# Second-convolution weight product recast as seven block products interleaved with the main steps, plus weight-sign folding and a deeper x-load ring in the attention set-up

A Trainium2 kernel in Tile, reviewed for correctness before it was run.

## The reference

~~~python
import numpy as np
import jax
import jax.numpy as jnp
def _softmax(x, axis=-1):
    return jax.nn.softmax(x, axis=axis)
def _gelu(x):
    return jax.nn.gelu(x, approximate=True)
def _silu(x):
    return jax.nn.silu(x)
def _sigmoid(x):
    return jax.nn.sigmoid(x)
def _layernorm(x, axis=-1, eps=1e-5):
    m = jnp.mean(x, axis=axis, keepdims=True)
    v = jnp.var(x, axis=axis, keepdims=True)
    return (x - m) / jnp.sqrt(v + eps)
def _scatter_add(tgt, idx, src, axis=0):
    return tgt.at[idx].add(src)
def _segment_sum(src, seg, n):
    return jax.ops.segment_sum(src, seg, n)
kernel_name = 'mk_adj_preln_d2_adj_512_122af1'
def setup_inputs(seed: int = 0):
    np.random.seed(seed)
    _w = jnp.asarray
    def _rec_inputs():
        import jax
        import jax.numpy as jnp
        _gk = jax.random.key(seed)
        x = -0.0002928 + 1 * jax.random.normal(jax.random.fold_in(_gk, 1), (3327, 512), jnp.float32)
        _a = jax.random.bernoulli(jax.random.fold_in(_gk, 2), 0.00480914, (3327, 3327))
        _a = jnp.logical_or(_a, jnp.swapaxes(_a, -1, -2))
        _a = jnp.logical_or(_a, jnp.eye(3327, dtype=bool))
        _af = _a.astype(jnp.float32)
        _af = _af * jax.random.uniform(jax.random.fold_in(_gk, 3), (3327, 3327), jnp.float32, 0.05, 5.41998)
        adj = _af
        return x, adj
    x, adj = _rec_inputs()
    def _L0_gnn_setup():
        import jax, jax.numpy as jnp
        import numpy as np
        N = 8192
        D = 512
        key = jax.random.key(seed)
        ks = jax.random.split(key, 6)
        s = 1.0 / np.sqrt(D)
        return {'x': jax.random.normal(ks[0], (N, D), jnp.float32), 'spatial_encoding': jax.random.normal(ks[1], (N, N), jnp.float32), 'edge_encoding': jax.random.normal(ks[2], (N, N), jnp.float32), 'Wq': jax.random.normal(ks[3], (D, D), jnp.float32) * s, 'bq': jnp.zeros((D,), jnp.float32), 'Wk': jax.random.normal(ks[4], (D, D), jnp.float32) * s, 'bk': jnp.zeros((D,), jnp.float32), 'Wv': jax.random.normal(ks[5], (D, D), jnp.float32) * s, 'bv': jnp.zeros((D,), jnp.float32)}
    _L0_gnn_all = _L0_gnn_setup()
    _L0_gnn_in = {k: v for k, v in _L0_gnn_all.items() if k in ('Wq', 'bq', 'Wk', 'bk', 'Wv', 'bv', )}
    del _L0_gnn_all
    def _L1_gnn_setup():
        import jax, jax.numpy as jnp
        import numpy as np
        N = 4096
        D_IN = 512
        D_OUT = 512
        key = jax.random.key(seed)
        k1, k2, k3 = jax.random.split(key, 3)
        X = jax.random.normal(k1, (N, D_IN), dtype=jnp.float32)
        A = jax.random.uniform(k2, (N, N), dtype=jnp.float32)
        W = jax.random.normal(k3, (D_OUT, D_IN), dtype=jnp.float32) * (1.0 / np.sqrt(D_IN))
        return {'X': X, 'A': A, 'W': W}
    _L1_gnn_all = _L1_gnn_setup()
    _L1_gnn_in = {k: v for k, v in _L1_gnn_all.items() if k in ('W', )}
    del _L1_gnn_all
    return {
        "x": x,
        "adj": adj,
        "L0_gnn_Wq": _L0_gnn_in["Wq"],
        "L0_gnn_bq": _L0_gnn_in["bq"],
        "L0_gnn_Wk": _L0_gnn_in["Wk"],
        "L0_gnn_bk": _L0_gnn_in["bk"],
        "L0_gnn_Wv": _L0_gnn_in["Wv"],
        "L0_gnn_bv": _L0_gnn_in["bv"],
        "L1_gnn_W": _L1_gnn_in["W"],
    }
def reference(x, adj, L0_gnn_Wq, L0_gnn_bq, L0_gnn_Wk, L0_gnn_bk, L0_gnn_Wv, L0_gnn_bv, L1_gnn_W):
    import jax
    import jax.numpy as jnp
    def _L0_gnn_ref(x, spatial_encoding, edge_encoding, Wq, bq, Wk, bk, Wv, bv):
        import jax, jax.numpy as jnp
        import numpy as np
        N = 8192
        D = 512
        q = x @ Wq.T + bq
        k = x @ Wk.T + bk
        v = x @ Wv.T + bv
        scale = 1.0 / jnp.sqrt(jnp.asarray(q.shape[-1], q.dtype))
        a = q @ k.T * scale + spatial_encoding + edge_encoding
        attn = jax.nn.softmax(a, axis=-1)
        return attn @ v
    def _L1_gnn_ref(X, A, W):
        import jax, jax.numpy as jnp
        import numpy as np
        N = 4096
        D_IN = 512
        D_OUT = 512
        A2 = A + jnp.eye(A.shape[0], dtype=A.dtype)
        dscale = jnp.diagonal(A2) ** (-0.5)
        temp = A2 @ X @ W.T
        A_norm = dscale[:, None] * A2 * dscale[None, :]
        return jax.nn.relu(A_norm @ temp)
    h = jnp.maximum(_layernorm(x, axis=-1), 0.0)
    x = x + _L0_gnn_ref(h, adj, adj, L0_gnn_Wq, L0_gnn_bq, L0_gnn_Wk, L0_gnn_bk, L0_gnn_Wv, L0_gnn_bv)
    h = jnp.maximum(_layernorm(x, axis=-1), 0.0)
    x = x + _L1_gnn_ref(h, adj, L1_gnn_W)
    return x
~~~

## The kernel before

This version passed the check below.

Parts that the change does not touch are left out, as marked.

~~~python
import itertools
import math
from contextlib import ExitStack, contextmanager
import concourse.bass as bass
import concourse.tile as tile
from concourse import mybir
from concourse.masks import make_identity
from concourse._compat import with_exitstack
F32 = mybir.dt.float32
AF = mybir.ActivationFunctionType
ALU = mybir.AluOpType
AX = mybir.AxisListType
P = 128
BW = 512
EPS = 1e-5
LOWEST = -3.4028234e38
SMALL, LARGE, RATIO = 1e-20, 1e20, 1024.0
ORDER = ("p5", "p1", "p6", "p7", "p2", "p3", "p4")
B_OF = {"p1": "B11", "p2": "B21", "p3": "B22", "p4": "T4", "p5": "T1", "p6": "T2", "p7": "T3"}
A_OF = {"p1": "A11", "p2": "A12", "p3": "S4", "p4": "A22", "p5": "S1", "p6": "S2", "p7": "S3"}
SUMS = ("S3", "S1", "S2", "S4")
HALF = 13
PAIRS = 6
STRIPS = (0, 14)
HT = (7, 6)
H = tuple(n * P for n in HT)
Q = tuple(n * P // 2 for n in HT)
ROW = tuple(STRIPS[s] + y * HT[s] + k for y in range(2) for s in range(2) for k in range(HT[s]))
# ... lines 29 to 42 left out
):
    nc = tc.nc
    N = out.shape[0]
    NP, D = x.shape
    DC = D // P
    NT = NP // P
    scale = 1.0 / math.sqrt(D)
    E = D // 2
    def pieces(n):
        m = n - n % 16
        return [(0, m), (m, n)] if m and m < n else [(0, n)]
    def store(dst, src, n, queue=nc.gpsimd):
        for a, z in pieces(n):
            queue.dma_start(dst[a:z], src[a:z])
    arena = ctx.enter_context(tc.tile_pool(name="arena", bufs=1))
    banks = ctx.enter_context(tc.tile_pool(name="banks", bufs=1, space=bass.MemoryType.PSUM))
    def large(k, shape, name):
        return arena.tile(shape, F32, name=name, tag=f"large{k}")
    def mid(k, shape, name):
        return arena.tile(shape, F32, name=name, tag=f"mid{k}")
    def half(k, shape, name):
        return arena.tile(shape, F32, name=name, tag=f"half{k}")
    def bank(k, name):
        return banks.tile([P, BW], F32, name=name, tag=f"bank{k}")
    def ring(*slots):
        turn = itertools.cycle(slots)
        def take(shape, name):
# ... lines 70 to 73 left out
    def in_order(*engines):
# ... lines 75 to 79 left out
        for ins in traced[begin:]:
            if ins.engine in engines:
                if ins.engine in last:
                    tc.add_manual_dep(ins, last[ins.engine].name,
# ... lines 84 to 86 left out
    const = ctx.enter_context(tc.tile_pool(name="const", bufs=1))
    dram = ctx.enter_context(tc.tile_pool(name="dram", bufs=1, space=bass.MemoryType.DRAM))
    small = ctx.enter_context(tc.tile_pool(name="small", bufs=4))
    ident = const.tile([P, P], F32, name="ident")
    make_identity(nc, ident)
    mhalf = const.tile([P, 1], F32, name="mhalf")
    nc.vector.memset(mhalf, -0.5)
    ones = const.tile([P, 1], F32, name="ones")
    nc.vector.memset(ones, 1.0)
    pad = const.tile([P, 1], F32, name="pad")
    nc.vector.memset(pad, 0.0)
    if N < NP:
        nc.gpsimd.affine_select(pad, pad, pattern=[[0, 1]], compare_op=ALU.is_gt, fill=-1000.0,
                                base=N - (NT - 1) * P, channel_multiplier=-1)
    padding = const.tile([P, 1], F32, name="padding")
    nc.vector.tensor_scalar(padding, pad, -1e-3, None, op0=ALU.mult)
    bq_sb = const.tile([P, DC], F32, name="bq_sb")
    tot = const.tile([P, NT], F32, name="tot")
    E_AT = {"A12": 0, "A22": 1, "A11": 2, "S1": 3, "S3": 4, "S2": 5, "S4": 6}
    qd = dram.tile([P, DC, NP], F32, name="qd")
    pd = [[dram.tile([P, len(E_AT), H[s]], F32, name=f"p{s}_{t}") for t in range(HALF)] for s in range(2)]
    sumd = [[dram.tile([P, len(SUMS), H[s]], F32, name=f"sum{s}_{t}") for t in range(HALF)] for s in range(2)]
    totd = dram.tile([1, NP], F32, name="totd")
    x1d = [dram.tile([P, D], F32, name=f"x1d{i}") for i in range(NT)]
    rowd = [[dram.tile([P, D], F32, name=f"row{g}_{i}") for i in range(NT)] for g in range(3)]
    t2d = [[dram.tile([P, 4, P], F32, name=f"t2{g}_{t}") for t in range(PAIRS + 1)] for g in range(3)]
    def four_sums(o, g):
        nc.vector.tensor_add(o[:, 0:2], g[:, 0:4:3], g[:, 1:2].to_broadcast([P, 2, g.shape[-1]]))
        nc.vector.tensor_add(o[:, 2], o[:, 1], g[:, 0])
        nc.vector.tensor_add(o[:, 3], o[:, 2], g[:, 2])
    def four_differences(b):
        yield nc.vector.tensor_sub(b[4], b[0], b[1])
        yield nc.vector.tensor_add(b[5], b[3], b[4])
        yield nc.vector.tensor_sub(b[6], b[1], b[3])
        yield nc.vector.tensor_sub(b[7], b[2], b[5])
    def diagonal(a, r0, c0):
        lo, hi = max(r0, c0), min(r0 + P, c0 + a.shape[-1])
        return (slice(lo - c0, hi - c0), ident[:, lo - r0 : hi - r0]) if lo < hi else None
    def norm(src):
        st = small.tile([P, 6], F32, name="st")
        nc.vector.bn_stats(st, src)
        mv = small.tile([P, 2], F32, name="mv")
        nc.vector.bn_aggr(mv, st)
        ve = small.tile([P, 1], F32, name="ve")
        nc.vector.tensor_scalar(ve, mv[:, 1:2], EPS, None, op0=ALU.add)
        rstd = small.tile([P, 1], F32, name="rstd")
        nc.gpsimd.tensor_tensor(rstd, ve, mhalf, op=ALU.pow)
        def bias():
            nb = small.tile([P, 1], F32, name="nb")
            nc.vector.scalar_tensor_tensor(nb, mv[:, 0:1], -1.0, rstd, op0=ALU.mult, op1=ALU.mult)
            return nb
        return rstd, bias
    PACKS = ((0, 4), (4, 3), (7, 3), (10, 3))
    TURN = (1, 2, 0, 3)
    A = {"m1": 0, "p2": 1, "p4": 2, "p5": 3, "p6": 4, "p7": 5, "p3": 6}
    B = {"m1": 0, "p2": 2, "p3": 3, "p5": 4, "p6": 5, "p7": 6, "p4": 7}
    hp = [large(k, [P, 7, 2, n * P], f"hp{k}") for k, (_, n) in enumerate(PACKS)]
    def h_of(t, product, c):
        k = next(k for k, (a, n) in enumerate(PACKS) if a <= t < a + n)
        o = (t - PACKS[k][0]) * P
        return hp[k][:, A[product], c, o : o + P]
    def psum_ring(*ks):
        turn = itertools.cycle(ks)
        return lambda name: bank(next(turn), name)
    x_bank, y_bank, z_bank, tp_bank = psum_ring(0, 1), psum_ring(2, 3), psum_ring(4, 5), psum_ring(6, 7)
    class Chain:
        before = None
        def __init__(self, product, first, more, last):
            X, Y, Z = x_bank("X"), y_bank("Y"), z_bank("Z")
            product(Y, "m1", True)
            first(0, Y, -1)
            product(Z, "p5", True)
            first(3, Z, -1)
            product(X, "p2", True)
            more(0, X)
            product(Y, "p6", False)
            first(1, Y, -1)
            Chain.finish()
            product(Z, "p3", False)
            more(1, Z)
            product(Y, "p7", False)
            more(3, Y)
            def rest():
                product(Y, "p4", False)
                first(2, Y, 1)
                last()
            Chain.before = rest
        @staticmethod
        def finish():
            if Chain.before:
                Chain.before()
            Chain.before = None
    x_ring = ring(*((mid, k) for k in range(10, 15)), (half, 13), (half, 14))
    n_ring = ring(*((mid, k) for k in range(4)))
    def load_x(i, queue=nc.sync):
        xt = x_ring([P, D], "xt")
        queue.dma_start(xt, x[ROW[i] * P : (ROW[i] + 1) * P])
        return xt
    order = [(k, t + y * HALF) for k in TURN for t in range(PACKS[k][0], sum(PACKS[k])) for y in range(2)]
    def blocks(slots, name):
        return [b[:, k] for b in (half(j, [P, 2, 2, E], name) for j in slots) for k in range(2)]
    w_q, w_k = ([half(k, [P, 2, D], name) for k in slots] for name, slots in (("wq", (0, 1)), ("wk", (2, 3))))
    first = {}
    for c in range(DC):
        for w, src, queue in ((w_q, wq, nc.sync), (w_k, wk, nc.scalar)):
            queue.dma_start(w[c // 2][:, c % 2], src[c * P : (c + 1) * P])
        if c > 0:
            for (_, i), queue in zip(order[2 * c - 2 : 2 * c], (nc.sync, nc.scalar)):
                first[i] = load_x(i, queue)
    nc.sync.dma_start(bq_sb, bq)
    M = blocks(range(4, 8), "M")
    u = const.tile([P, DC], F32, name="u")
    zero = half(12, [P, P], "zero")
    nc.vector.memset(zero, 0.0)
    idle = bank(5, "idle")
    for _ in range(8):
        nc.tensor.matmul(idle[:, :P], zero, zero, start=True, stop=True)
    ps = [bank(k, "mm") for k in range(DC)]
    for c in range(DC):
        for r in range(DC):
            nc.tensor.matmul(ps[r], w_q[c // 2][:, c % 2, r * P : (r + 1) * P], w_k[c // 2][:, c % 2],
                             start=c == 0, stop=c == DC - 1)
    for r in range(DC):
        for z in range(2):
            nc.scalar.mul(M[2 * (r // 2) + z][:, r % 2], ps[r][:, z * E : (z + 1) * E], scale)
    for _ in four_differences(M):
        pass
    nc.scalar.mul(M[0], M[0], -1.0)
    def h_transposed(k):
        a, n = PACKS[k]
        for _, i in (o for o in order if o[0] == k):
            xt = first.pop(i) if i in first else load_x(i)
            rstd, bias = norm(xt)
            ht = n_ring([P, D], "ht")
            nc.scalar.activation(ht, xt, AF.Relu, bias=bias(), scale=rstd)
            nc.gpsimd.dma_start(rowd[0][ROW[i]], ht)
            pt = tp_bank("tp").rearrange("p (c e) -> p c e", c=DC)
            for c in range(DC):
                nc.tensor.transpose(pt[:, c], ht[:, c * P : (c + 1) * P], ident)
            w = slice((i % HALF - a) * P, (i % HALF - a + 1) * P)
            if i < HALF:
                nc.scalar.copy(hp[k][:, 0:2, :, w], pt.rearrange("p (a c) e -> p a c e", a=2))
            else:
                nc.scalar.copy(hp[k][:, 2, :, w], pt[:, 2:4])
                nc.vector.tensor_add(hp[k][:, 3, :, w], hp[k][:, 2, :, w], pt[:, 0:2])
# ... lines 232 to 234 left out
    def project_q(k):
        a, n = PACKS[k]
        w = n * P
        qs = [half(8 + j, [P, 2, BW], "qs") for j in range(4)]
        def chain(o):
            def product(ps, name, start):
                for c in range(2):
                    nc.tensor.matmul(ps[:, :w], M[B[name]][:, c, o * P : (o + 1) * P], hp[k][:, A[name], c],
                                     start=start and c == 0, stop=c == 1, skip_group_check=True)
            def first(j, ps, sign):
                d = 2 * (j % 2) + o
                nc.scalar.activation(qs[j][:, o, :w], ps[:, :w], AF.Identity, bias=u[:, d : d + 1], scale=float(sign))
            def more(j, ps):
                nc.vector.tensor_add(qs[j][:, o, :w], qs[j][:, o, :w], ps[:, :w])
            def last():
                if o == 1:
                    for j in range(4):
# ... lines 252 to 298 left out
    class Pair:
        def __init__(self, n, t):
            self.n, self.t = n, t
            self.s, self.q = groups[n]
            self.wd, self.c = Q[self.s], self.q * Q[self.s]
            self.g = adjacency(self.s, self.q, t)
        def to(self, dst):
            return dst[self.s][self.t][:, :, self.c : self.c + self.wd]
        def sum_of_adjacency(self, m):
# ... lines 308 to 317 left out
            if m == 1:
                nc.gpsimd.dma_start(self.to(sumd)[:, 0:2], self.o)
        def multiply(self, qt):
            wd, g = self.wd, self.g
            a = [g[0][:, 0], g[0][:, 1], g[1][:, 0], g[1][:, 1]]
            def product(ps, name, start):
                for k in range(2):
                    nc.tensor.matmul(ps[:, :wd], h_of(self.t, name, k), qt[B[name]][:, k], start=start and k == 0,
                                     stop=k == 1, skip_group_check=True)
            def first(n, ps, sign):
                nc.vector.scalar_tensor_tensor(a[n], a[n], 2.0, ps[:, :wd], op0=ALU.mult,
                                               op1=ALU.add if sign > 0 else ALU.subtract)
# ... lines 330 to 379 left out
    def beside_of(k):
        def on(j, what, *args):
            if 0 <= j < len(steps):
                getattr(pairs[j], what)(*args)
        def difference():
            if k < len(steps) and steps[k][1] >= 6:
                next(more_of, None)
# ... lines 387 to 425 left out
    ROLE = {"p1": 0, "p6": 2, "p7": 4, "p5": 6, "p2": 7, "p3": 1, "p4": 5, "p8": 3}
# ... lines 427 to 429 left out
    def judge():
        if N < NP:
            other = small.tile([P, 1], F32, name="other")
            nc.vector.tensor_sub(other, tot[:, NT - 2 : NT - 1], tot[:, NT - 1 :])
            nc.vector.scalar_tensor_tensor(tot[:, NT - 1 :], other, padding, tot[:, NT - 1 :], op0=ALU.mult, op1=ALU.add)
        within = small.tile([P, NT], F32, name="within")
        nc.vector.tensor_scalar(within, tot, SMALL, None, op0=ALU.is_ge)
        good = small.tile([P, NT], F32, name="good")
        nc.vector.scalar_tensor_tensor(good, tot, LARGE, within, op0=ALU.is_le, op1=ALU.mult)
        most = small.tile([P, 2], F32, name="most")
# ... lines 440 to 446 left out
    def judged():
        ps, one = verdict[0], small.tile([1, 4], F32, name="one")
        nc.vector.reduce_sum(one[:, 0:1], ps[:1, :NT], axis=AX.X)
        nc.vector.tensor_reduce(one[:, 1:2], ps[:1, P : 2 * P], axis=AX.X, op=ALU.max)
        nc.vector.tensor_reduce(one[:, 2:3], ps[:1, 2 * P : 3 * P], axis=AX.X, op=ALU.min)
        nc.vector.scalar_tensor_tensor(one[:, 3:4], one[:, 2:3], RATIO, one[:, 1:2], op0=ALU.mult, op1=ALU.is_ge)
        nc.vector.scalar_tensor_tensor(one[:, 3:4], one[:, 0:1], NT * P - 0.5, one[:, 3:4], op0=ALU.is_ge, op1=ALU.mult)
        nc.vector.tensor_scalar(bad, one[:, 3:4], 0.5, None, op0=ALU.is_lt)
    sd = const.tile([P, NT], F32, name="sd")
    rs = const.tile([P, NT], F32, name="rs")
    def weights(src):
        w = [half(k, [P, 2, D], "w") for k in (12, 13)]
        for c in range(DC):
            nc.sync.dma_start(w[c // 2][:, c % 2], src[c * P : (c + 1) * P])
        return [w[c // 2][:, c % 2] for c in range(DC)]
    mh = const.tile([P, NT], F32, name="mh")
    nc.vector.memset(mh, -0.5)
    dg = const.tile([P, NT], F32, name="dg")
    bvs = []
    def prepare():
        wv_w1.append(weights(wvT))
        bvs.append(half(11, [P, D], "bv_sb"))
        nc.sync.dma_start(bvs[0], bass.AP(tensor=bv.tensor, offset=bv.offset, ap=[[0, P], [1, D]]))
        LD = adjT.shape[1]
        with nc.allow_non_contiguous_dma(reason="the diagonal, once"):
            nc.sync.dma_start(dg, bass.AP(tensor=adjT.tensor, offset=adjT.offset, ap=[[LD + 1, P], [P * (LD + 1), NT]]))
    def prepared():
        nc.vector.reciprocal(rs, tot)
        nc.vector.tensor_scalar(dg, dg, 1.0, None, op0=ALU.add)
        nc.gpsimd.tensor_tensor(sd, dg, mh, op=ALU.pow)
    wv_w1 = []
    def other_weights():
        wv_w1.append(weights(w1T))
    parts = {}
    def view(k, j):
        if k not in parts:
            n = PACKS[k][1]
            parts[k] = large(k, [P, n, 4, Q[0]], f"part{k}")
        return parts[k][:, j]
    def turns(*views):
        turn = itertools.cycle(views)
        return lambda: view(*next(turn))
    a_ring = turns((0, 0), (0, 1), (0, 2), (0, 3), (1, 0))
    o_ring3 = turns((1, 1), (1, 2), (2, 0))
    b_ring = ring(*((half, k) for k in (0, 1, 2, 3, 8, 9, 10)))
    r_ring = ring(*((half, k) for k in (4, 5, 6, 7)))
    cts = {}
    def set_up():
        free = [view(k, j)[:, 2 * m : 2 * m + 2] for k, j in ((2, 2), (3, 0), (3, 1), (3, 2)) for m in range(2)]
        free = [f.rearrange("p a w -> p (a w)") for f in free] + [mid(k, [P, H[0]], f"ct{k}") for k in range(10)]
        for s in range(2):
            cts[s] = [[free.pop()[:, : H[s]] for d in range(DC)] for y in range(2)]
        cts["to"] = [free.pop() for k in range(2)]
    spare = [(mid, k) for k in range(10, 15)]
    job_ring = ring(*spare[2:], (half, 14))
    x_slots = [lambda k=k: view(2, 1).rearrange("p a w -> p (a w)")[:, k * D : (k + 1) * D] for k in range(3)]
    x_slots = itertools.cycle([*x_slots, lambda: mid(10, [P, D], "xt")])
    h_ring = ring((mid, 11))
    ts_ring = ring(*spare[:3])
    xr_ring = ring(*spare[:3], (half, 14))
    out_ring = ring((half, 12), (half, 13), *spare[3:])
    xr_last = ring(*((half, k) for k in (4, 5, 6)))
    out_last = ring((half, 12), (half, 13), *spare[2:], (half, 14))
    def left(g, s, what, t):
        js = [HALF - 1] if t is None else [t, t + PAIRS]
        a = a_ring().rearrange("p a w -> p (a w)")[:, : len(js) * H[s]].rearrange("p (k w) -> p k w", k=len(js))
        diagonals = []
        for k, j in enumerate(js):
            if g == 0:
                nc.sync.dma_start(a[:, k], pd[s][j][:, E_AT[what], :])
                continue
            if what in SUMS:
                nc.sync.dma_start(a[:, k], sumd[s][j][:, SUMS.index(what), :])
                continue
            y, z = int(what[1]) - 1, int(what[2]) - 1
            r0, c0 = ROW[z * HALF + j] * P, STRIPS[s] * P + y * H[s]
            nc.sync.dma_start(a[:, k], adjT[r0 : r0 + P, c0 : c0 + H[s]])
            d = diagonal(a[:, k], r0, c0)
            if d:
                diagonals.append((a[:, k, d[0]], d[1]))
        return a.rearrange("p k (y w) -> p k y w", y=2), diagonals
    class Right:
        def __init__(self, g, r, t):
            self.g, self.r = g, r
            self.its = (HALF - 1,) if t is None else (t, t + PAIRS)
            self.n = len(self.its)
            self.t2 = t2d[g][PAIRS if t is None else t]
        def rows(self, dst, h, z):
            for k, i in enumerate(self.its):
                src = rowd[self.g][ROW[h * HALF + i]]
# ... lines 537 to 565 left out
    class Step:
        def __init__(self, g, r, s, t, right):
            self.g, self.r, self.s, self.t, self.right = g, r, s, t, right
        def load(self):
            self.a, self.diagonals = left(self.g, self.s, A_OF[self.r], self.t)
        def sums(self):
            for a, d in self.diagonals:
                nc.vector.tensor_add(a, a, d)
# ... lines 574 to 576 left out
            four_sums(self.o, self.a.rearrange("p k y w -> p (k y) w"))
        def multiply(self, ps):
            a, b, w = self.a, self.right.b, Q[self.s]
            if self.t is None:
# ... lines 581 to 591 left out
    class Gather:
        def __init__(self, r, s, last):
            ct, hw, qw = cts[s], H[s], Q[s]
            def region(y, z):
# ... lines 596 to 601 left out
        def parts(self, of):
            return [of[k][:, w] for k, w in self.spots]
        def first(self, ps):
            p = {k: ps[k][:, : self.width] for k in ("p1", "p6", "p7", "p5")}
            c11, c12, c21, c22 = self.parts(self.to)
# ... lines 607 to 626 left out
        def settle(self):
            r11, r12, r21, r22 = self.regions
            for k, to in enumerate(self.to):
# ... lines 630 to 635 left out
                elif not self.place and not self.last:
                    t = {"p2": r11, "p3": r12, "p4": r21}[self.r]
                    nc.vector.tensor_add(t[k], t[k], to)
    def where(i):
        s = int(i >= STRIPS[1])
        return (s, *divmod(i - STRIPS[s], HT[s]))
    class Job:
        def __init__(self, k, s, j):
            self.k, self.s, self.j = k, s, j
        def load(self):
# ... lines 646 to 648 left out
            nc.sync.dma_start(self.a, sumd[s][j][:, 1 + self.k])
            nc.sync.dma_start(self.b, adjT[r0 : r0 + P, c0 : c0 + w])
            self.d = diagonal(self.b, r0, c0)
        def make(self):
            nc.vector.tensor_add(self.a, self.a, self.b)
            if self.d:
                nc.vector.tensor_add(self.a[:, self.d[0]], self.a[:, self.d[0]], self.d[1])
            nc.gpsimd.dma_start(sumd[self.s][self.j][:, 2 + self.k], self.a)
    def times_weights(i, w):
        s, y, k = where(i)
        ps = bank(ROLE["p8"], "p8")
        for d in range(DC):
            nc.tensor.matmul(ps, cts[s][y][d][:, k * P : (k + 1) * P], w[d], start=d == 0, stop=d == DC - 1)
        return ps
    xts = {}
    def attend_load(i):
        xts[i] = next(x_slots)()
        nc.scalar.dma_start(xts[i], x[i * P : (i + 1) * P])
    def attend(i):
        xt, ps = xts[i], times_weights(i, wv_w1[0])
        nc.vector.scalar_tensor_tensor(xt, ps, rs[:, i : i + 1], xt, op0=ALU.mult, op1=ALU.add)
        nc.vector.tensor_add(xt, xt, bvs[0])
        nc.gpsimd.dma_start(x1d[i], xt)
        normed[i] = norm(xt)
    def attended(i):
        h1 = h_ring([P, D], "h1")
        nc.scalar.activation(h1, xts[i], AF.Relu, bias=normed[i][1](), scale=normed[i][0])
        nc.gpsimd.dma_start(rowd[1][i], h1)
    normed = {}
    def temp(i):
        ps = times_weights(i, wv_w1[1])
        ts = ts_ring([P, D], "ts")
        nc.scalar.mul(ts, ps, sd[:, i : i + 1])
        nc.gpsimd.dma_start(rowd[2][i], ts)
    xrs = {}
    def finish_load(i, z=(0, 1)):
        c0, c1 = z[0] * E, (z[-1] + 1) * E
        xrs[i] = xr_ring([P, D], "xr")
        nc.scalar.dma_start(xrs[i][:, c0:c1], x1d[i][:, c0:c1])
    def last_load(i):
        xr = xr_last([P, 2, E], "xr")
        for k in range(2):
            xrs[i + k] = xr[:, k]
            nc.scalar.dma_start(xr[:, k], x1d[i + k][:, 0:E])
    def finish(i, z=(0, 1), spot=None, queue=nc.gpsimd):
        s, y, k = where(i)
        n = min(P, N - i * P)
        c0, c1 = z[0] * E, (z[-1] + 1) * E
        xr = xrs[i]
        pt = bank(ROLE["p8"] if spot is None else spot, "pt")
        for d in range(c0 // P, c1 // P):
            nc.tensor.transpose(pt[:, d * P : (d + 1) * P], cts[s][y][d][:, k * P : (k + 1) * P], ident)
        o = (out_ring if spot is None else out_last)([P, D], "r")
        nc.scalar.activation(o[:, c0:c1], pt[:, c0:c1], AF.Relu, scale=sd[:, i : i + 1])
        nc.vector.tensor_add(o[:, c0:c1], o[:, c0:c1], xr[:, c0:c1])
        store(out[i * P : i * P + n, c0:c1], o[:n, c0:c1], n, queue)
    every = (*range(PAIRS), None)
    rights = {(g, r, t): Right(g, r, t) for g in range(3) for r in ORDER for t in every}
    steps = [Step(g, r, s, t, rights[g, r, t]) for g in range(3) for r in ORDER for s in range(2) for t in every]
    between = {}
    def number_of(g, r, s, t):
        return ((g * len(ORDER) + r) * 2 + s) * len(every) + t
    def at(k, what, *args):
        between.setdefault(k, []).append((what, args))
    early = []
    for g in range(3):
        for n, r in enumerate(ORDER):
            for t, e in enumerate(every):
                k = number_of(g, n, 0, t)
                rh = rights[g, r, e]
                for what, when in ((rh.load, k - 5), (rh.make, k - 3)):
                    if when < 0:
                        early.append(what)
                    else:
                        at(when, what)
    jobs = [Job(k, s, j) for k in range(2) for s in range(2) for j in range(HALF)]
    k0, k1 = number_of(0, 0, 1, 0), number_of(1, 5, 0, 0) - 4
    for n, job in enumerate(jobs):
        k = k0 + n * (k1 - k0) // len(jobs)
        at(k, job.load)
        at(k + 2, job.make)
    def rows(g, k, i, *z):
        if g == 0:
            at(k - 2, attend_load, i)
            at(k, attend, i)
            at(k + 1, attended, i)
        elif g == 1:
            at(k, temp, i)
        else:
            at(k - 1, finish_load, i, *z)
            at(k, finish, i, *z)
    for g in range(2):
        k = number_of(g, 5, 1, 2)
        for i in ROW:
            if steps[k].t is None:
                k += 1
            rows(g, k, i)
            k += 1
    within = {}
    for (n, s, t), its in {
        (5, 1, 2): (0,), (5, 1, 3): (1,), (5, 1, 4): (2,), (5, 1, 5): (3,),
        (6, 0, 0): (4,), (6, 0, 1): (5,), (6, 0, 2): (6, 17), (6, 0, 3): (14, 18), (6, 0, 4): (15, 19), (6, 0, 5): (16,),
        (6, 1, 2): (7, 8), (6, 1, 3): (9, 10), (6, 1, 4): (11, 12), (6, 1, 5): (None, 13),
    }.items():
        for i, when in zip(its, (between, within)):
            if i is not None:
                k = number_of(2, n, s, t)
                at(k - 1, finish_load, i)
                when.setdefault(k, []).append((finish, (i,)))
    for t, i in enumerate(range(20, NT)):
        rows(2, number_of(2, 4, 0, t), i, (1,))
    for n, i in enumerate(range(20, NT, 2)):
        at(number_of(2, 6, 1, 2) + n, last_load, i)
    for k, what in ((1, totals), (2, prepare), (6, prepared), (8, judge), (9, judged)):
        at(k, what)
    at(number_of(1, 1, 0, 4), other_weights)
    for k in range(3):
        steps[k].load()
    for what in early:
        what()
    for k in range(2):
        steps[k].sums()
    banks_of, gathers = {}, {}
    def run(k):
        step = steps[k]
        if k + 3 < len(steps):
            steps[k + 3].load()
        if step.t == 0:
            banks_of.update(seven())
        if not cts:
            set_up()
        if step.t is None:
            banks_of["p8"] = bank(ROLE["p1"], "p8")
        t, sums = step.t, steps[k + 2].sums if k + 2 < len(steps) else tuple
        if t == PAIRS - 1:
            gathers[step.r, step.s] = Gather(step.r, step.s, k == len(steps) - 2)
        gatherer = gathers.get((step.r, step.s))
        for j, _ in enumerate(step.multiply(banks_of)):
            if j == 3 and t == PAIRS - 1 and gatherer.last:
                gatherer.first(banks_of)
            for what, args in within.get(k, ()) if j == 3 else ():
                what(*args)
        if t is None:
            gatherer.rest(banks_of)
        sums()
        if t == PAIRS - 1 and not gatherer.last:
            gatherer.first(banks_of)
        if t is None:
            gatherer.settle()
        for what, args in between.get(k, ()):
            what(*args)
    with in_order(*(e.engine for e in (nc.vector, nc.tensor, nc.gpsimd, nc.scalar, nc.sync))):
        for k in range(len(steps)):
            run(k)
        for n, i in enumerate(range(20, NT)):
            finish(i, (0,), (0, 2, 4, 6, 7, 1)[n], (nc.gpsimd, nc.sync)[n % 2])
    return flags[0]
@with_exitstack
def general_kernel(
# ... lines 808 to 816 left out
    bv: bass.AP,
    w1T: bass.AP,
    out: bass.AP,
):
    nc = tc.nc
    N, D = x.shape
    DC = D // P
    NT = (N + P - 1) // P
    NB = (N + BW - 1) // BW
    TB = BW // P
    scale = 1.0 / math.sqrt(D)
    def rows(i):
        return min(P, N - i * P)
    def width(b):
# ... lines 831 to 842 left out
    const = ctx.enter_context(tc.tile_pool(name="const", bufs=1))
    held = ctx.enter_context(tc.tile_pool(name="held", bufs=1))
    work = ctx.enter_context(tc.tile_pool(name="work", bufs=2))
    psum = ctx.enter_context(tc.tile_pool(name="psum", bufs=2, space=bass.MemoryType.PSUM))
    dram = ctx.enter_context(tc.tile_pool(name="dram", bufs=1, space=bass.MemoryType.DRAM))
    ident = const.tile([P, P], F32, name="ident")
    make_identity(nc, ident)
    mhalf = const.tile([P, 1], F32, name="mhalf")
    nc.vector.memset(mhalf, -0.5)
    bq_sb = const.tile([P, DC], F32, name="bq_sb")
    nc.sync.dma_start(bq_sb, bq)
    qh = [held.tile([P, DC, TB * P if b < NB - 1 else len(tiles_of(b)) * P], F32, name=f"qh{b}")
# ... lines 855 to 858 left out
    x1d = [dram.tile([rows(i), D], F32, name=f"x1d{i}") for i in range(NT)]
    def layernorm(dst, src, n):
        st = work.tile([P, 6], F32, name="st")
        nc.vector.bn_stats(st[:n], src)
        mv = work.tile([P, 2], F32, name="mv")
        nc.vector.bn_aggr(mv[:n], st[:n])
        ve = work.tile([P, 1], F32, name="ve")
        nc.vector.tensor_scalar(ve[:n], mv[:n, 1:2], EPS, None, op0=ALU.add)
        rstd = work.tile([P, 1], F32, name="rstd")
        nc.gpsimd.tensor_tensor(rstd[:n], ve[:n], mhalf[:n], op=ALU.pow)
        nc.vector.tensor_scalar(dst, src, mv[:n, 0:1], rstd[:n], op0=ALU.subtract, op1=ALU.mult)
    with tc.tile_pool(name="kv", bufs=1) as kv:
        hT = [kv.tile([P, DC, width(b)], F32, name=f"hT{b}") for b in range(NB)]
        v = [kv.tile([P, D], F32, name=f"v{i}") for i in range(NT)]
        with tc.tile_pool(name="proj", bufs=1) as proj:
            def load_x(i):
                xt = proj.tile([P, D], F32, name="xt", bufs=4)
# ... lines 876 to 879 left out
            def weight(nm, src, tag):
                w[nm] = proj.tile([P, DC, D], F32, name=f"w{nm}", tag=tag)
# ... lines 882 to 884 left out
            bv_sb = proj.tile([P, D], F32, name="bv_sb")
            nc.sync.dma_start(bv_sb, bass.AP(tensor=bv.tensor, offset=bv.offset, ap=[[0, P], [1, D]]))
            M = proj.tile([P, DC, D], F32, name="M")
            u = proj.tile([P, DC], F32, name="u")
            def merged():
                for r in range(DC):
                    ps = psum.tile([P, D], F32, name="mm", bufs=4)
# ... lines 892 to 895 left out
                for r in range(DC):
                    ps = psum.tile([P, D], F32, name="mm", bufs=4)
# ... lines 898 to 901 left out
            def h_transposed(b):
                for i in tiles_of(b):
# ... lines 904 to 906 left out
                    pt = psum.tile([P, DC, P], F32, name="tp")
# ... lines 908 to 910 left out
            def project(b):
                wd = width(b)
                for o in range(DC):
                    ps = psum.tile([P, BW], F32, name="mm", bufs=4)
# ... lines 915 to 919 left out
                for i in tiles_of(b):
                    n, t = rows(i), i % TB
                    ps = psum.tile([P, D], F32, name="av")
# ... lines 923 to 934 left out
        sp = att.enter_context(tc.tile_pool(name="sp", bufs=2 * NB))
        S = {}
        def scores(i):
            n = rows(i)
            qb, t = divmod(i, TB)
            mx = work.tile([P, NB], F32, name="mx")
            ch = []
            for c in range(NB):
                wd = width(c)
                s = sp.tile([P, BW], F32, name="s")
                load(s[:n, :wd], adj[i * P : i * P + n, c * BW : c * BW + wd], n)
                ch.append(s)
            xt = work.tile([P, D], F32, name="xr")
            load(xt[:n], x[i * P : i * P + n], n)
            for c in range(NB):
                wd = width(c)
                ps = psum.tile([P, BW], F32, name="mm", bufs=4)
# ... lines 952 to 956 left out
            nmx = work.tile([P, 1], F32, name="nmx")
            nc.vector.tensor_reduce(nmx[:n], mx[:n], axis=AX.X, op=ALU.max, negate=True)
            sums = work.tile([P, NB], F32, name="sums")
# ... lines 960 to 963 left out
            tot = work.tile([P, 1], F32, name="tot")
            nc.vector.reduce_sum(tot[:n], sums[:n], axis=AX.X)
            rs = work.tile([P, 1], F32, name="rs")
            nc.vector.reciprocal(rs[:n], tot[:n])
            S[i] = ch, xt, rs
        def transposed(i, c):
            n = rows(i)
            pt = psum.tile([P, TB, P], F32, name="tp")
            sb = work.tile([P, TB, P], F32, name="pT", bufs=3)
# ... lines 973 to 982 left out
        def attend(i):
            n = rows(i)
            _, xt, rs = S[i]
            ps = psum.tile([P, D], F32, name="av")
# ... lines 987 to 996 left out
            y = work.tile([P, D], F32, name="y", bufs=1)
# ... lines 998 to 1006 left out
    with tc.tile_pool(name="conv", bufs=1) as conv:
        w1 = conv.tile([P, DC, D], F32, name="w1")
        nc.sync.dma_start(w1, w1T.rearrange("(c p) o -> p c o", p=P))
        ts = [conv.tile([P, D], F32, name=f"ts{i}") for i in range(NT)]
        dg = [conv.tile([P, 1], F32, name=f"dg{i}") for i in range(NT)]
        sd = [conv.tile([P, 1], F32, name=f"sd{i}") for i in range(NT)]
        def chunk(j, b, diagonal):
            m, wd = rows(j), width(b)
            a = conv.tile([P, BW], F32, name="a", bufs=12)
            load(a[:m, :wd], adjT[j * P : j * P + m, b * BW : b * BW + wd], m)
            if j // TB == b:
# ... lines 1018 to 1020 left out
                if diagonal:
                    junk = conv.tile([P, P], F32, name="junk", bufs=2)
# ... lines 1023 to 1026 left out
        def temp(b, axt):
            for i in tiles_of(b):
                n, t = rows(i), i % TB
                ps = psum.tile([P, D], F32, name="av")
# ... lines 1031 to 1035 left out
        for b in range(NB):
            wd = width(b)
            acc = [psum.tile([P, BW], F32, name="mm", bufs=4) for _ in range(DC)]
            for j in range(NT):
                m = rows(j)
                a = chunk(j, b, True)
                for d in range(DC):
                    nc.tensor.matmul(acc[d][:, :wd], h1(j)[:, d, :], a[:m, :wd],
                                     start=j == 0, stop=j == NT - 1)
                if j == 1 and waiting:
                    temp(*waiting)
            axt = conv.tile([P, DC, BW], F32, name="axt", bufs=2)
            for d in range(DC):
# ... lines 1049 to 1051 left out
        for b in range(NB):
            its = tiles_of(b)
            acc = [psum.tile([P, D], F32, name="mm", bufs=4) for _ in its]
            res = []
            for i in its:
                xr = conv.tile([P, D], F32, name="x1", bufs=8)
                load(xr, x1d[i], rows(i))
                res.append(xr)
            for j in range(NT):
                m = rows(j)
                a = chunk(j, b, False)
                for t, i in enumerate(its):
                    n = rows(i)
                    nc.tensor.matmul(acc[t][:n], a[:m, t * P : t * P + n], ts[j][:m],
                                     start=j == 0, stop=j == NT - 1)
                if j == 1 and waiting:
                    temp(*waiting)
                    waiting = None
            for t, i in enumerate(its):
                n = rows(i)
                r = conv.tile([P, D], F32, name="r", bufs=4)
# ... lines 1073 to 1075 left out
def kernel(x, adj, L0_gnn_Wq, L0_gnn_bq, L0_gnn_Wk, L0_gnn_bk, L0_gnn_Wv, L0_gnn_bv, L1_gnn_W):
# ... lines 1077 to 1081 left out
    def padded(a):
# ... lines 1083 to 1086 left out
        return t
    def turned(a):
        return np.ascontiguousarray(np.asarray(a).T)
    def columns(a):
# ... lines 1091 to 1104 left out
    for name, a in ins.items():
        arrays[f"in_{name}_dram"] = a
        args.append(nc.dram_tensor(f"in_{name}_dram", a.shape, mybir.dt.from_np(a.dtype), kind="ExternalInput").ap())
    out = nc.dram_tensor("out_dram", x.shape, F32, kind="ExternalOutput").ap()
    with tile.TileContext(nc) as tc:
        with tc.tile_pool(name="flag", bufs=1) as flag:
            bad = flag.tile([1, 1], mybir.dt.int32, name="bad")
# ... lines 1112 to 1117 left out
~~~

## The change

The product of the aggregated features with `w1T`, formerly four full-width matmuls per row tile, becomes a 2x2 Winograd scheme over pairs of row tiles. Each pair needs seven half-width products in one spare PSUM bank, slotted between the main step's own products. The weight differences are built once on the vector engine, and `nsd` supplies the negative row scale. The set-up also writes the negated first block of `M` directly and gives the x loads four more slots.

~~~diff
--- before.py
+++ after.py
@@ -113,10 +113,11 @@
     def four_sums(o, g):
         nc.vector.tensor_add(o[:, 0:2], g[:, 0:4:3], g[:, 1:2].to_broadcast([P, 2, g.shape[-1]]))
         nc.vector.tensor_add(o[:, 2], o[:, 1], g[:, 0])
         nc.vector.tensor_add(o[:, 3], o[:, 2], g[:, 2])
-    def four_differences(b):
-        yield nc.vector.tensor_sub(b[4], b[0], b[1])
+    def four_differences(b, first=0):
+        if first == 0:
+            yield nc.vector.tensor_sub(b[4], b[0], b[1])
         yield nc.vector.tensor_add(b[5], b[3], b[4])
         yield nc.vector.tensor_sub(b[6], b[1], b[3])
         yield nc.vector.tensor_sub(b[7], b[2], b[5])
     def diagonal(a, r0, c0):
@@ -175,9 +176,9 @@
         def finish():
             if Chain.before:
                 Chain.before()
             Chain.before = None
-    x_ring = ring(*((mid, k) for k in range(10, 15)), (half, 13), (half, 14))
+    x_ring = ring(*((mid, k) for k in range(6, 15)), (half, 13), (half, 14))
     n_ring = ring(*((mid, k) for k in range(4)))
     def load_x(i, queue=nc.sync):
         xt = x_ring([P, D], "xt")
         queue.dma_start(xt, x[ROW[i] * P : (ROW[i] + 1) * P])
@@ -207,12 +208,13 @@
             nc.tensor.matmul(ps[r], w_q[c // 2][:, c % 2, r * P : (r + 1) * P], w_k[c // 2][:, c % 2],
                              start=c == 0, stop=c == DC - 1)
     for r in range(DC):
         for z in range(2):
-            nc.scalar.mul(M[2 * (r // 2) + z][:, r % 2], ps[r][:, z * E : (z + 1) * E], scale)
-    for _ in four_differences(M):
+            turned = -scale if r < 2 and z == 0 else scale
+            nc.scalar.mul(M[2 * (r // 2) + z][:, r % 2], ps[r][:, z * E : (z + 1) * E], turned)
+    nc.vector.scalar_tensor_tensor(M[4], M[0], -1.0, M[1], op0=ALU.mult, op1=ALU.subtract)
+    for _ in four_differences(M, 1):
         pass
-    nc.scalar.mul(M[0], M[0], -1.0)
     def h_transposed(k):
         a, n = PACKS[k]
         for _, i in (o for o in order if o[0] == k):
             xt = first.pop(i) if i in first else load_x(i)
@@ -473,11 +475,25 @@
     def prepared():
         nc.vector.reciprocal(rs, tot)
         nc.vector.tensor_scalar(dg, dg, 1.0, None, op0=ALU.add)
         nc.gpsimd.tensor_tensor(sd, dg, mh, op=ALU.pow)
+        nc.scalar.mul(nsd, sd, -1.0)
     wv_w1 = []
+    W, differences = [], []
     def other_weights():
-        wv_w1.append(weights(w1T))
+        b11, b21, b22, t1, t2, t3 = blocks((11, 12, 13), "w1")
+        b12, t4 = (mid(k, [P, 2, E], "w1") for k in (10, 11))
+        W.extend((b11, b12, b21, b22, t1, t2, t3, t4))
+        for z in range(2):
+            for y in range(2):
+                block = w1T[z * E : (z + 1) * E, y * E : (y + 1) * E]
+                nc.sync.dma_start(W[2 * z + y], block.rearrange("(c p) e -> p c e", p=P))
+        differences.append(four_differences(W))
+    def difference():
+        next(differences[0])
+    def turn_sign():
+        nc.scalar.mul(W[0], W[0], -1.0)
+    nsd = const.tile([P, NT], F32, name="nsd")
     parts = {}
     def view(k, j):
         if k not in parts:
             n = PACKS[k][1]
@@ -501,9 +517,10 @@
     job_ring = ring(*spare[2:], (half, 14))
     x_slots = [lambda k=k: view(2, 1).rearrange("p a w -> p (a w)")[:, k * D : (k + 1) * D] for k in range(3)]
     x_slots = itertools.cycle([*x_slots, lambda: mid(10, [P, D], "xt")])
     h_ring = ring((mid, 11))
-    ts_ring = ring(*spare[:3])
+    ts_slots = [lambda k=k: view(2, 1).rearrange("p a w -> p (a w)")[:, k * D : (k + 1) * D] for k in range(3)]
+    ts_slots = itertools.cycle([*ts_slots, *(lambda k=k: mid(k, [P, D], "ts") for k in range(12, 15))])
     xr_ring = ring(*spare[:3], (half, 14))
     out_ring = ring((half, 12), (half, 13), *spare[3:])
     xr_last = ring(*((half, k) for k in (4, 5, 6)))
     out_last = ring((half, 12), (half, 13), *spare[2:], (half, 14))
@@ -674,13 +691,41 @@
         h1 = h_ring([P, D], "h1")
         nc.scalar.activation(h1, xts[i], AF.Relu, bias=normed[i][1](), scale=normed[i][0])
         nc.gpsimd.dma_start(rowd[1][i], h1)
     normed = {}
-    def temp(i):
-        ps = times_weights(i, wv_w1[1])
-        ts = ts_ring([P, D], "ts")
-        nc.scalar.mul(ts, ps, sd[:, i : i + 1])
-        nc.gpsimd.dma_start(rowd[2][i], ts)
+    PARTS = (("p2", 1, True, 0, 1), ("m1", 0, True, 0, -1), ("p5", 1, False, 3, -1), ("p6", 0, False, 1, -1),
+             ("p3", 1, False, 1, 1), ("p7", 0, False, 3, 1), ("p4", 0, False, 2, 1))
+    AFTER = ((0, 0), (0, 2), (0, 4), (0, 6), (1, 1), (1, 3), (1, 5))
+    class Temp:
+        def __init__(self, *its):
+            self.its = its
+        def sums(self):
+            a11, a12, a21, a22 = self.blocks = [
+                [cts[s][y][2 * z + c][:, k * P : (k + 1) * P] for c in range(2)]
+                for s, y, k in map(where, self.its) for z in range(2)
+            ]
+            self.o = half(14, [P, 4, 2, P], "rows")
+            for k, x, y in ((1, a21, a22), (2, None, a11), (3, None, a12), (0, a11, a21)):
+                for c in range(2):
+                    nc.vector.tensor_add(self.o[:, k, c], self.o[:, {2: 1, 3: 2}[k], c] if x is None else x[c], y[c])
+        def product(self, j):
+            name, h, new, n, sign = PARTS[j]
+            if j == 0:
+                self.ps = bank(ROLE["p8"], "pw").rearrange("p (k e) -> p k e", k=2)
+                self.to = [next(ts_slots)() for _ in self.its]
+            left, ps = {"m1": 0, "p2": 1, "p4": 3}.get(name), self.ps[:, h]
+            for c in range(2):
+                a = self.o[:, {"p7": 0, "p5": 1, "p6": 2, "p3": 3}[name], c] if left is None else self.blocks[left][c]
+                nc.tensor.matmul(ps, a, W[B[name]][:, c], start=new and c == 0, stop=c == 1, skip_group_check=True)
+            i = self.its[n // 2]
+            to, by = self.to[n // 2][:, n % 2 * E : (n % 2 + 1) * E], (sd if sign > 0 else nsd)[:, i : i + 1]
+            if name in ("p2", "p5", "p6", "p4"):
+                nc.scalar.mul(to, ps, by)
+            else:
+                nc.vector.scalar_tensor_tensor(to, ps, by, to, op0=ALU.mult, op1=ALU.add)
+            if j == len(PARTS) - 1:
+                for i, ts in zip(self.its, self.to):
+                    nc.gpsimd.dma_start(rowd[2][i], ts)
     xrs = {}
     def finish_load(i, z=(0, 1)):
         c0, c1 = z[0] * E, (z[-1] + 1) * E
         xrs[i] = xr_ring([P, D], "xr")
@@ -707,8 +752,9 @@
     steps = [Step(g, r, s, t, rights[g, r, t]) for g in range(3) for r in ORDER for s in range(2) for t in every]
     between = {}
     def number_of(g, r, s, t):
         return ((g * len(ORDER) + r) * 2 + s) * len(every) + t
+    last_of = {}
     def at(k, what, *args):
         between.setdefault(k, []).append((what, args))
     early = []
     for g in range(3):
@@ -731,20 +777,27 @@
         if g == 0:
             at(k - 2, attend_load, i)
             at(k, attend, i)
             at(k + 1, attended, i)
-        elif g == 1:
-            at(k, temp, i)
         else:
             at(k - 1, finish_load, i, *z)
             at(k, finish, i, *z)
-    for g in range(2):
-        k = number_of(g, 5, 1, 2)
-        for i in ROW:
-            if steps[k].t is None:
-                k += 1
-            rows(g, k, i)
+    k = number_of(0, 5, 1, 2)
+    for i in ROW:
+        if steps[k].t is None:
             k += 1
+        rows(0, k, i)
+        k += 1
+    inserted = {}
+    k = number_of(1, 5, 1, 2)
+    for n in range(0, NT, 2):
+        if steps[k].t is None:
+            k += 1
+        w = Temp(*ROW[n : n + 2])
+        last_of[k - 1] = w.sums
+        for j, (later, m) in enumerate(AFTER):
+            inserted.setdefault((k + later, m), []).append((w, j))
+        k += 2
     within = {}
     for (n, s, t), its in {
         (5, 1, 2): (0,), (5, 1, 3): (1,), (5, 1, 4): (2,), (5, 1, 5): (3,),
         (6, 0, 0): (4,), (6, 0, 1): (5,), (6, 0, 2): (6, 17), (6, 0, 3): (14, 18), (6, 0, 4): (15, 19), (6, 0, 5): (16,),
@@ -760,9 +813,13 @@
     for n, i in enumerate(range(20, NT, 2)):
         at(number_of(2, 6, 1, 2) + n, last_load, i)
     for k, what in ((1, totals), (2, prepare), (6, prepared), (8, judge), (9, judged)):
         at(k, what)
-    at(number_of(1, 1, 0, 4), other_weights)
+    k = number_of(1, 4, 0, 0)
+    at(k, other_weights)
+    for n in range(4):
+        at(k + 3 + n, difference)
+    at(k + 8, turn_sign)
     for k in range(3):
         steps[k].load()
     for what in early:
         what()
@@ -782,22 +839,30 @@
         t, sums = step.t, steps[k + 2].sums if k + 2 < len(steps) else tuple
         if t == PAIRS - 1:
             gathers[step.r, step.s] = Gather(step.r, step.s, k == len(steps) - 2)
         gatherer = gathers.get((step.r, step.s))
-        for j, _ in enumerate(step.multiply(banks_of)):
-            if j == 3 and t == PAIRS - 1 and gatherer.last:
+        weighs = any((k, j) in inserted for j in range(7))
+        for j, _ in enumerate(itertools.chain((None,), step.multiply(banks_of))):
+            for w, n in inserted.get((k, j), ()):
+                w.product(n)
+            if j == 4 and t == PAIRS - 1 and gatherer.last:
                 gatherer.first(banks_of)
-            for what, args in within.get(k, ()) if j == 3 else ():
+            for what, args in within.get(k, ()) if j == 4 else ():
                 what(*args)
+            if weighs and j == 2:
+                sums()
         if t is None:
             gatherer.rest(banks_of)
-        sums()
+        if not weighs:
+            sums()
         if t == PAIRS - 1 and not gatherer.last:
             gatherer.first(banks_of)
         if t is None:
             gatherer.settle()
         for what, args in between.get(k, ()):
             what(*args)
+        if k in last_of:
+            last_of[k]()
     with in_order(*(e.engine for e in (nc.vector, nc.tensor, nc.gpsimd, nc.scalar, nc.sync))):
         for k in range(len(steps)):
             run(k)
         for n, i in enumerate(range(20, NT)):
~~~

## The check

The check is the build for the chip, then a run in the instruction-level simulator with its race detector on. The run must end, and the outputs must be finite and agree with the reference within bounds. The ways it can end:

A. it passes
B. a data race: two accesses to the same memory (SBUF, PSUM or DRAM) that nothing orders, a PSUM bank conflict among them
C. a semaphore race: a wait that different increments can meet, or an increment or clear that is not ordered with a wait and can change what the wait sees
D. deadlock or hang: instructions wait on each other for ever, whether the build finds the cycle, the simulator stops, or the run times out
E. NaN or inf turns up in an output or on the way
F. wrong values: finite, but they differ from the reference by more than the check allows
G. a read of memory that was never written or still holds another tile's data, or an access out of bounds
H. the build refuses the kernel: no space, an operand or instruction that the hardware rules do not allow, or a check of the builder such as low-precision accumulation
I. the chip stops the program with an error

## The review, before the run

**Algebra.** `sums` builds o1=a21+a22, o2=o1+a11, o3=o2+a12 and o0=a11+a21. `four_differences(W)` gives T1=b11-b12, T2=b22+T1, T3=b12-b22 and T4=b21-T2. `turn_sign` then negates b11, so m1=-a11·b11. Tracing `PARTS`:
- Block 0 is p2-m1 = a11·b11+a12·b21.
- Block 1 is -(m1+p6)+(p5+p3).
- Block 3 is -p5+(m1+p6+p7).
- Block 2 is m1+p6+p7+p4.

These are the same signs as `Chain`, which already passed. `W[2 * z + y]` and `B` agree. The row scale uses `its[n // 2]`.

**PSUM written-bits (least trusted place).** p2 starts in half 1, then m1 starts in half 0 of the same bank. By the Trainium skill's "PSUM — Partial Sum Buffer", a starting matmul clears the bits of the whole 2 KiB bank over the written quadrants. So p5, with `new` False, overwrites the stale p2 and then accumulates. No later start follows, so p6, p7 and p4 add to m1, and p3 adds to p5. The p2 read is traced before m1, and Tile serialises same-bank pairs of two engines within one tile.

**Bank reuse.** Bank 3 is taken at j=0 and last read at `(k + 1, 5)`. The next pair starts at k+2 or later. `finish` first uses the bank in step 252.

**Step schedule.** Pairs start at 177, 179, 182, 184, 186, 189, 191, 193, 196, 198, 200, 203 and 205, so neither step of a pair has `t` None.
- Pair (6,14) sums at the end of 183; strip 1's upper half settles at 181.
- Pair (19,7) sums at the end of 190; strip 0's lower half settles at 188.
- Pair (20,21) sums at the end of 199; the settle is at 195.
- Strip 0 is last read at 199, and the third product's gather first writes it at 201. Strip 1 is last read at 206, before 208.

**`rowd[2]` write before read.** Right loads for (2, p5) run at 191 to 197 and need only ROW[0..12]. ROW[6] and ROW[7] are stored at 185, ROW[11] at 190 and ROW[12] at 192. T2 loads begin at 219, after the last store at 206.

**Slot reuse, all bufs=1.**
- half11–13 and mid10–11 held `bv_sb`, `wvT`, xt and h1 until about step 111; `other_weights` writes from 154. The output and residual rings return at 251.
- half14 and mid12–14 belong to jobs, whose last `make` is at 162; the first `Temp.sums` is at the end of 176.
- `self.o` in half14 is last read by p7 at `(k + 1, 3)`, before the next `sums`.
- `ts` views lie in `view(2, 1)`: 3·512=1536 of 1792 elements, and the attend phase is finished with them.

Every old tile's last access precedes the new tile's first write in trace order, so `in_order` adds no cycle.

**Loop shift.** The `itertools.chain((None,), …)` prefix moves the old j==3 to j==4, and both uses were updated. Moving `sums()` to j==2 writes step k+2's slot in a ring of three, which is not step k's.

**Weights.** Differences run at 157–160 and `turn_sign` at 162, after T1 has read b11. For `M`, M[0] is written as -scale·B11, and M[4]=(-M[0])-M[1] is B11-B12, as before.

**Operand rules.** The `scalar_tensor_tensor` in `Temp.product` has one PSUM tensor, one SBUF tensor and a [P,1] scalar. Matmul outputs are 256 fp32 columns.

**Space.** `nsd` adds about 128 B, and half14 may grow from 896 to 1024 floats (512 B). Large, mid and half tags total about 208,384 B against about 212,992 usable ("SBUF — State Buffer" in the Trainium skill). Constants and small tiles come to roughly 3.6 KB. It is tight but appears to fit.

**x ring.** mid6–9 now also hold x tiles. Adjacency tiles are created in `Pair.__init__`, defined after the projection code, so a slot cycle looks unlikely. The omitted lines prevent full proof.

**Numerics.** One more fp32 Winograd level on finite values adds rounding near 1e-6 relative. The padded row is finite.

Chances: A 80%, B 2%, C 1%, D 5%, E 1%, F 5%, G 2%, H 4%, I 0%.

Forecast: A.

## The result

The version passed the check. It also gave the right result on a Trainium2 chip.

## An earlier try

An earlier version of this change deadlocked:

~~~text
DeadlockException: Deadlock detected!
Tile w1_7434 (needed by I-7443, InstDMACopy from kernel.py::490) is waiting for a slot of tag 'half11' of pool 'arena' (bufs=1); all of that tag's slots are held by w1_7433.
If the tiles on a line above must be live at the same time, raise bufs= for their tag or give some of them another tag.
  line 1175, in kernel: with tile.TileContext(nc) as tc:
~~~

From that version to this one:

~~~diff
--- before.py
+++ after.py
@@ -474,22 +474,21 @@
             nc.sync.dma_start(dg, bass.AP(tensor=adjT.tensor, offset=adjT.offset, ap=[[LD + 1, P], [P * (LD + 1), NT]]))
     def prepared():
         nc.vector.reciprocal(rs, tot)
         nc.vector.tensor_scalar(dg, dg, 1.0, None, op0=ALU.add)
         nc.gpsimd.tensor_tensor(sd, dg, mh, op=ALU.pow)
         nc.scalar.mul(nsd, sd, -1.0)
     wv_w1 = []
     W, differences = [], []
     def other_weights():
-        b = [half(j, [P, 2, 2, E], "w1")[:, k] for j in (11, 12, 13) for k in range(2)]
-        b[1:1] = [mid(10, [P, 2, E], "w1")]
-        b.append(mid(11, [P, 2, E], "w1"))
-        W.extend(b)
+        b11, b21, b22, t1, t2, t3 = blocks((11, 12, 13), "w1")
+        b12, t4 = (mid(k, [P, 2, E], "w1") for k in (10, 11))
+        W.extend((b11, b12, b21, b22, t1, t2, t3, t4))
         for z in range(2):
             for y in range(2):
                 block = w1T[z * E : (z + 1) * E, y * E : (y + 1) * E]
                 nc.sync.dma_start(W[2 * z + y], block.rearrange("(c p) e -> p c e", p=P))
         differences.append(four_differences(W))
     def difference():
         next(differences[0])
     def turn_sign():
         nc.scalar.mul(W[0], W[0], -1.0)
~~~

## Why

**The block list and its slots.** Here the earlier try decides. It built the blocks with `[half(j, [P, 2, 2, E], "w1")[:, k] for j in (11, 12, 13) for k in range(2)]`, which calls `half` once for each `(j, k)` and so creates two tiles of each one-slot tag.

After its `b[1:1]` insertion, `W[0]` was the first `half11` tile, `W[1]` was `mid10`, and `W[2]` was the second `half11` tile. The load loop fills `W[2 * z + y]`, so it writes `W[0]` first and `W[2]` third. The holder, `w1_7433`, therefore comes first in the code and the waiter, `w1_7434`, comes later.

The waiter's DMA needs the holder's release, and the release needs every `m1` product, because `B["m1"]` is 0. `PARTS` puts `p2` before `m1`, `B["p2"]` is 2, and `in_order` keeps PE in that order. So the first `m1` stands behind a `p2` that needs the waiting load, and the cycle is closed.

The passing version uses `blocks`, whose inner generator `(half(j, [P, 2, 2, E], name) for j in slots)` creates one tile per slot. Both `k` views come from that tile, giving three tiles and six blocks.

**Two sums in one bank.** `p2` starts in half 1 and its scalar read is traced before `m1`. `m1` then starts in half 0, which clears the written-bits of the whole bank. `p5`, with `new` False, overwrites the old `p2`, and nothing starts after it, so `p3` adds to `p5` while `p6`, `p7` and `p4` add to `m1`. If `p5` were marked as a start, `m1`'s bits would be cleared and `p6` would overwrite it, giving finite wrong values (not run).

**First touch of each output block.** Blocks 0, 3, 1 and 2 are first written by `nc.scalar.mul` for `p2`, `p5`, `p6` and `p4`. `m1`, `p3` and `p7` read and update blocks 0, 1 and 3, each after the first write of its own block. Swapping a pair would read unwritten or old bytes (not run).

**When `cts` may be read.** For conflicting accesses Tile enforces the order in which the code is written; it cannot tell that a read is placed too late. Pair (12,13) starts at step 198 and finishes at 199, and strip 0 is gathered anew at 201. The last pair finishes at 206, and strip 1 is gathered anew at 208. In those two steps `gatherer.first` is traced after the `multiply` loop that holds the inserted products, so a delay that carried a product past that call could make it read the next result without any race (not run).

**Weights.** `other_weights` runs at step 154, the four differences at 157 to 160, and `turn_sign` at 162. T1 thus sees the positive b11 and `m1` the negative. For `M`, `M[0]` is born negative and `scalar_tensor_tensor(M[4], M[0], -1.0, M[1], …)` restores the sign.

**Shared tags.** The last job's `make` is at 162, and the first `Temp.sums` takes `half14` at the end of 176. The w1 block in `mid10`, b12, is last read by the third difference at 159, and the one in `mid11`, T4, by `p4` at 206; `finish_load` first takes a slot of `xr_ring` at 251.

**Not settled.** The adjacency slots, and so the full case for `x_ring` over `mid6` to `mid9`, lie in lines left out. The pass shows that they fit, not by how much. The numerical margin and the gain in time are not shown. Only the slot slip has a failing run.

## On a chip

A simulator pass alone leaves open real timing and the chip's own fp32 matmul rounding. The result states that the version also gave the right result on a Trainium2 chip; the number of runs, the error size and the speed are not shown. The new weight products do not lean on PSUM state left by an earlier kernel, since each pair opens its bank with the starting `p2` matmul.

## The review in hindsight

The forecast was right. The deciding steps were the PSUM trace ("No later start follows, so p6, p7 and p4 add to m1, and p3 adds to p5") and the numbered schedule of pairs against settles, stores and gathers. Both hold when recounted.

There is one real gap. Under slot reuse the review compares the new tiles in "half11–13 and mid10–11" with the older tenants and with the rings that return at 251, but not with each other. It never counts how many tiles `other_weights` creates per tag. The earlier try failed exactly there: two live tiles of `half11` created by one comprehension. The line that closes the question is in `blocks`, where `half` is called in the inner generator over `slots` and `k` only takes views. The claim that "`in_order` adds no cycle" needed that count, because old tenants leaving in time says nothing about two new tiles of the same tag.

Its caution over `x_ring` and over space was fair, given the lines left out.

## What to carry to other kernels

When a list comprehension cuts tiles into views, count the calls to the allocator, not the views: with a one-slot tag a call repeated by the inner loop makes several tiles of that tag, and if two of them must be live at once the build finds a deadlock. Compare new tiles of a tag with each other as well as with the older tenants. When two sums share a PSUM bank, write down every start in issue order, because on trn2 a start clears the written-bits of the whole bank over the quadrants it writes (the Trainium skill, "PSUM — Partial Sum Buffer").
